# A change to a kernel

A Trainium2 kernel in raw Bass. Each change is traced through the code before it is run; then its result is given, and at the end why.

## The inputs

From the reference program:

~~~python
kernel_name = 'mk_seq_preln_d2_jaxref_r8_c53f82'
~~~

The reference program's inputs, by name, type and shape:

~~~text
L0_attn_x: float32 [2, 1024, 256]
L0_attn_Wq: float32 [256, 256]
L0_attn_Wk: float32 [256, 256]
L0_attn_Wv: float32 [256, 256]
L0_attn_Wo: float32 [256, 256]
L0_ffn_weight: float32 [256, 256]
L0_ffn_gamma: float32 [256]
L0_ffn_beta: float32 [256]
L0_ffn_ln_weight: float32 [256]
L0_ffn_ln_bias: float32 [256]
L1_attn_W_Q: float32 [16, 256, 128]
L1_attn_W_K: float32 [16, 256, 128]
L1_attn_W_V: float32 [16, 256, 128]
L1_attn_W_O: float32 [16, 128, 256]
L1_attn_b_Q: float32 [16, 128]
L1_attn_b_K: float32 [16, 128]
L1_attn_b_V: float32 [16, 128]
L1_attn_b_O: float32 [256]
L1_ffn_gate_weight: float32 [64, 256]
L1_ffn_Wg: float32 [64, 176, 256]
L1_ffn_Wu: float32 [64, 176, 256]
L1_ffn_Wd: float32 [64, 256, 176]
L1_ffn_Sg: float32 [352, 256]
L1_ffn_Su: float32 [352, 256]
L1_ffn_Sd: float32 [256, 352]
~~~

## The kernel

This version passes the check below. Parts that the changes do not touch are left out, as marked.

~~~python
from contextlib import ExitStack
import numpy as np
import concourse.bass as bass
from concourse import mybir
F32 = mybir.dt.float32
F16 = mybir.dt.float16
BF16 = mybir.dt.bfloat16
U32 = mybir.dt.uint32
ALU = mybir.AluOpType
ACT = mybir.ActivationFunctionType
AX = mybir.AxisListType
ds = bass.ds
P = 128
B, S, D = 2, 1024, 256
T = B * S
NT = T // P
BT = S // P
DC = D // P
# ... lines 19 to 23 left out
E, M, C = 64, 176, 96
MH = M // 2
K, NG, TG = 6, 8, 3
GS = E // NG
MS = 352
SM = [(m, min(P, MS - m)) for m in range(0, MS, P)]
NMS = len(SM)
NEG = -1e30
OOB = 65536
ZD = 24
def constants():
# ... lines 35 to 41 left out
    mask = np.where(np.arange(P)[:, None] >= np.arange(P)[None, :], 0.0, NEG).astype(np.float32)
    before = (np.arange(P)[:, None] < np.arange(P)[None, :]).astype(np.float32)
    iota = np.broadcast_to(np.arange(C, dtype=np.float32), (P, C))
    token = np.arange(T, dtype=np.float32).reshape(NT, P).T
    last = np.where(np.arange(P) == C - 1, OOB, -T).astype(np.float32)[:, None]
# ... lines 47 to 51 left out
def build(nc, t_in, out):
    g = Prog()
    with ExitStack() as ctx:
        def sb(name, shape, dt=F32, c=ctx):
            return c.enter_context(nc.sbuf_tensor(name, shape, dt))
        made = {}
        def sem(name):
            if name not in made:
                made[name] = ctx.enter_context(nc.semaphore(name))
            return made[name]
        g.sb, g.sem, g.t = sb, sem, t_in
        g.bank = [ctx.enter_context(nc.psum_tensor(f"bank{i}", [P, 2, 512], F32)) for i in range(4)]
        g.x = sb("x", [P, NT, D])
        g.identf = sb("identf", [P, P])
# ... lines 66 to 119 left out
def norm(nc, g, tag, kind, loads=None, pool_work=None):
# ... lines 121 to 125 left out
    s_kept = g.sem(f"{tag}_stored") if kind == "keep" else None
    with ExitStack() as c:
# ... lines 128 to 130 left out
        tmp = g.sb(f"{tag}_tmp", [P, 2, NT], F32, c)
        xn = g.xn if kind == "keep" else g.sb(f"{tag}_xnb", [P, NT, D], F32, c)
# ... lines 133 to 135 left out
        with nc.Block() as block:
            def evac(eng, p):
                eng.wait_ge(s_tr, N0 // 2 + p + 1)
                for c_ in range(DC):
                    src = g.bank[p % 2][:, 0, c_ * 256:(c_ + 1) * 256]
                    dst = g.xT[:, c_, p * 256:(p + 1) * 256]
# ... lines 142 to 147 left out
                    elif kind == "ffn":
                        ins = eng.activation(dst, src, ACT.Identity, bias=g.lnb[:, c_:c_ + 1],
                                             scale=g.lnw[:, c_:c_ + 1])
# ... lines 151 to 156 left out
                def chained(ins):
                    nonlocal n
                    n += 1
                    ins.then_inc(s_ch, 1)
                    dve.wait_ge(s_ch, n)
# ... lines 162 to 246 left out
def ffn_weights(g, c):
    s_in, s_scale, s_ab, s_all, s_sg = [g.sem(f"fw_{n}") for n in ("in", "scale", "absmax", "all", "sign")]
# ... lines 249 to 251 left out
    def loads(sp):
        sp.dma_start(w[:, :, :], g.t["ffn_w"].rearrange("(c p) n -> p c n", p=P)).then_inc(s_in, 16)
        sp.dma_start(gam[:, :], g.t["gamma"].partition_broadcast(P)).then_inc(s_in, 16)
        sp.dma_start(g.beta[:, :], g.t["beta"].partition_broadcast(P)).then_inc(s_in, 16)
        sp.dma_start(g.lnw[:, :], g.t["ln_w"]).then_inc(s_in, 16)
        sp.dma_start(g.lnb[:, :], g.t["ln_b"]).then_inc(s_in, 16)
        sp.wait_ge(s_in, 80)
# ... lines 259 to 272 left out
def l0_buffers(nc, g, c0, c):
# ... lines 274 to 277 left out
    g.xT = g.sb("xT0", [P, DC, T], F32, c)
    g.w0 = g.sb("wqkv0", [P, DC, 3 * D], F32, c)
    g.rope = g.sb("rope", [P, BT, 2, DH0], F32, c)
    s_in = g.sem("q0_in")
    def loads(sp):
        sp.dma_start(g.w0[:, :, :], g.t["wqkv0"].rearrange("(c p) n -> p c n", p=P)).then_inc(s_in, 16)
        sp.dma_start(g.rope[:, :, :, :], g.t["c_rope"]).then_inc(s_in, 16)
        sp.dma_start(g.wo0[:, :, :], g.t["wo0"].rearrange("(c p) n -> p c n", p=P)).then_inc(s_in, 16)
        sp.wait_ge(s_in, 48)
    return loads
def l0_qkv(nc, g, sign, absmax, all_reduce, scaled):
    w, rope = g.w0, g.rope
    s_mm, s_sw = g.sem("q0_mm"), g.sem("q0_scaled")
    s_rot, s_v, s_add, s_hi, s_lo = [g.sem(f"q0_{n}") for n in ("rot", "v", "add", "hi", "lo")]
    with ExitStack() as c:
        rot = [g.sb(f"rot{i}", [P, 2, 2 * D], F32, c) for i in range(2)]
        with nc.Block() as block:
# ... lines 295 to 343 left out
            def _(pool):
                all_reduce(pool)
                for t in range(NT):
                    pool.wait_ge(s_rot, t + 1)
                    r = rot[t % 2]
                    pool.tensor_tensor(r[:, 0, :], r[:, 0, :], r[:, 1, :], ALU.add).then_inc(s_add, 1)
            @block.scalar
            def _(act):
                sign(act)
                for t in range(NT):
                    act.wait_ge(s_mm, t + 1)
                    hs = slice(t // BT * H, (t // BT + 1) * H)
                    act.activation(g.v0[:, hs, t % BT, :], g.bank[2 + t % 2][:, 0, 0:D].rearrange(
                        "p (h d) -> p h d", d=DH0), ACT.Copy).then_inc(s_v, 1)
                    act.wait_ge(s_add, t + 1)
# ... lines 359 to 362 left out
def l0_attention(nc, g, w_begin, w_split, w_load, w_store):
# ... lines 364 to 381 left out
    ORDER = (0, 7, 1, 6, 2, 5, 3, 4)
    EARLY = 6
    with ExitStack() as c:
# ... lines 385 to 407 left out
        with nc.Block() as block:
            @block.gpsimd
            def _(pool):
# ... lines 411 to 418 left out
                def fetch(m):
# ... lines 420 to 423 left out
                    q, k, done = qh[m % 4], kh[m % 2], w_in[m % 2]
                    for a in range(2):
                        src = g.qk[:, m:m + 1, :, 0, :].rearrange("p o t d -> p (o t) d")
                        pool.tensor_copy(q[:, :, a * 2 * DH0:(a + 1) * 2 * DH0], src).then_inc(done, 1)
                        src = g.qk[:, m:m + 1, :, 1, a * DH0:(a + 1) * DH0].rearrange("p o t d -> p (o t) d")
                        dst = k[:, :, a * 2 * DH0:(a + 1) * 2 * DH0].rearrange("p t (r d) -> p t r d", r=2)
                        pool.tensor_copy(dst, src.unsqueeze(2).to_broadcast([P, BT, 2, DH0])).then_inc(done, 1)
                    pool.memset(q[:, :, MC:MC + 1], 0.0).then_inc(done, 1)
# ... lines 432 to 481 left out
            def max_scores(pe, t, m, s):
# ... lines 483 to 489 left out
                for c4 in range(-(-(i + 1) // 4)):
                    w_ = min(4, i + 1 - 4 * c4) * P
# ... lines 492 to 523 left out
            def _(pe):
                pe.nop().then_inc(pv_ready, 1)
# ... lines 526 to 529 left out
                def step(which, p, n, s, h, k):
# ... lines 531 to 537 left out
                    for c4 in range(-(-width // 512)):
                        w_ = min(512, width - c4 * 512)
# ... lines 540 to 563 left out
            def _(act):
                def zt_copy(q):
                    act.wait_ge(pv_ready, q + 2)
                    act.activation(zts[:, :], zT, ACT.Copy).then_inc(zt_out, 1)
# ... lines 568 to 582 left out
            def _(dve):
# ... lines 584 to 588 left out
                def z_out(q, n0):
# ... lines 590 to 593 left out
                    for h, groups in ((0, range(CH)), *((1, range(j, j + 1)) for j in range(CH))):
                        at = slice(groups[0], groups[-1] + 1)
                        q0 = CH - 1 - groups[0] if h else 0
                        dst = g.zl[:, ds(n0 + h, 1), q0 * 2 * DH0:(q0 + len(groups)) * 2 * DH0].rearrange(
# ... lines 598 to 618 left out
def l1_weights(g, c):
# ... lines 620 to 623 left out
    scale = g.sb("pw_scale", [P, 1], F32, c)
    s_in, s_split, s_set = [g.sem(f"pw_in{i}") for i in range(2)], g.sem("pw_split"), g.sem("pw_set")
# ... lines 626 to 628 left out
    def done(q):
        return 3 * min(q, H) + 2 * max(q - H, 0)
    def begin(pool):
        pool.memset(scale[:, :], float(DH1) ** -0.5).then_inc(s_set, 1)
        pool.wait_ge(s_set, 1)
    def split(pool, q):
        n, at = width(q), done(q)
        pool.wait_ge(s_in[q % 2], 16 * (q // 2 + 1))
        if q < H:
            wq = w[q % 2].rearrange("p (c n) -> p c n", c=DC)[:, :, 0:P]
            pool.tensor_tensor(wq, wq, scale[:, :].unsqueeze(2).to_broadcast([P, DC, P]), ALU.mult).then_inc(s_split, 1)
# ... lines 640 to 647 left out
    def load(sp, q):
        if q >= 2:
            sp.wait_ge(s_split, done(q - 1))
        src = g.t["wqkv1"][q].rearrange("p c n -> p (c n)") if q < H else \
            g.t["wo1"][:, 2 * (q - H):2 * (q - H) + 2, :].rearrange("p h n -> p (h n)")
        sp.dma_start(w[q % 2][:, 0:width(q)], src).then_inc(s_in[q % 2], 16)
    def store(sp, q):
        sp.wait_ge(s_split, done(q + 1))
# ... lines 656 to 659 left out
PSCALE = 32768.0
NCH = 6
def l1_fetch(g, eng, n, par, first):
    sem = g.sem("a1_w_first") if first else g.sem(f"a1_w{par}")
# ... lines 664 to 666 left out
def l1_attention(nc, g, b):
    PREP = {0: 0, 1: 1, 3: 2, 4: 3, 6: 4, 7: 5}
    NBUF = 4
    ORDER = (7, 0, 6, 1, 5, 2, 4, 3)
    blocks = [i + 1 for i in ORDER]
    s_ready, m_ready, e_ready, r_ready, p_hi, p_lo, v_done, g_ready, g_hi, g_lo, z_hi, z_lo, b_ready = \
        [g.sem(f"a1_{n}") for n in ("scores", "max", "exp", "inv", "p_hi", "p_lo", "values", "prep", "prep_hi",
# ... lines 674 to 690 left out
    with ExitStack() as c:
        probs = [g.sb(f"a1{b}_p{i}", [P, max(blocks[i::NBUF]) * P], F32, c) for i in range(NBUF)]
        parts = [g.sb(f"a1{b}_ph{i}", [P, 2 * max(blocks[i::NBUF]) * P], F16, c) for i in range(NBUF)]
        turned = [g.sb(f"a1{b}_pt{i}", [P, 2 * max(blocks[i::NBUF]), P], F16, c) for i in range(NBUF)]
# ... lines 695 to 727 left out
        def prep_hi(act, k, par, n):
# ... lines 729 to 734 left out
            else:
                act.activation(prep_dst(k, par, 0), G_ps[k % 2], ACT.Copy).then_inc(g_hi, 1)
# ... lines 737 to 756 left out
        with nc.Block() as block:
            @block.sync
            def _(sp):
                for n in range(N0, N0 + H):
                    for j in range(BT):
                        w_ = 2 * blocks[j] * P
# ... lines 763 to 765 left out
                        sp.dma_start_transpose(turned[j % NBUF][:, 0:2 * blocks[j], :],
                                               parts[j % NBUF][:, 0:w_]).then_inc(pt_in[j % NBUF], 16)
            @block.gpsimd
            def _(pool):
                def next_weights(n, par):
# ... lines 771 to 774 left out
                    pool.tensor_tensor(g.bias[par][:, :], g.bqk[:, ds(hb, 1), :].rearrange("p o q -> p (o q)"),
                                       g.bscale[:, :], ALU.mult).then_inc(b_ready, 1)
                    l1_fetch(g, pool, hb, par, False)
                def head(eng, n, par, which, more):
                    for j in range(BT):
# ... lines 780 to 782 left out
                        eng.tensor_tensor(rinv[:, par, j:j + 1], rinv[:, par, j:j + 1], g.pscale[:, :],
                                          ALU.mult).then_inc(r_ready, 1)
# ... lines 785 to 792 left out
            def _(pe):
# ... lines 794 to 801 left out
                def scores(eng, n, par, at_start, j):
# ... lines 803 to 809 left out
                    for c4 in range(-(-nb // 4)):
                        w_ = min(4, nb - 4 * c4) * P
# ... lines 812 to 821 left out
                def values(eng, nn, par, j, at_start):
                    slot, half, i = j % NBUF, j // 4, ORDER[j]
                    if j == 0:
                        eng.wait_ge(g_lo, nn * NCH + 6)
                    if j % 4 == 0 and not (at_start and j == 0):
                        eng.wait_ge(z_lo, nn * 2 + half)
                    eng.wait_ge(pt_in[slot], nn * 32 + (16 * half + 16))
# ... lines 829 to 837 left out
                def head(eng, n, par, which):
                    for j in steps(which):
# ... lines 840 to 851 left out
                        if (e := earlier(which, j, LAG)) is not None:
                            jj, before = e
# ... lines 854 to 857 left out
            def _(act):
                for k in range(NCH):
                    prep_hi(act, k, 0, N0)
                def head(eng, n, par, which):
                    for j in steps(which):
                        if (e := earlier(which, j, LAG + 1)) is not None and e[0] in (3, 7):
                            jj, before = e
                            nn = n - 1 if before else n
                            eng.wait_ge(v_done, nn * BT + (jj + 1))
                            eng.activation(z_dst(nn, jj // 4, 0), z_src, ACT.Copy,
                                           scale=1.0 / PSCALE).then_inc(z_hi, 1)
                        if (e := prep_due(which, j)) is not None:
                            k, before = e
                            prep_hi(eng, k, par if before else 1 - par, n if before else n + 1)
                        if j < BT:
# ... lines 873 to 875 left out
                            w_ = blocks[j] * P
# ... lines 877 to 879 left out
                        if (e := earlier(which, j, 1)) is not None:
                            jj, before = e
                            nn, p_ = (n - 1, 1 - par) if before else (n, par)
                            slot, w_ = jj % NBUF, blocks[jj] * P
                            eng.wait_ge(r_ready, nn * BT + (jj + 1))
                            if not (which == "first" and b == 0 and jj < NBUF):
                                eng.wait_ge(pt_in[slot], nn * 32 + 16 * (jj // 4))
                            eng.activation(parts[slot][:, 0:w_], probs[slot][:, 0:w_], ACT.Copy,
                                           scale=rinv[:, p_, jj:jj + 1]).then_inc(p_hi, 1)
                all_heads(act, head)
            @block.vector
            def _(dve):
                def maximum(eng, n, par, j):
                    eng.wait_ge(s_ready, n * BT + (j + 1))
                    eng.tensor_reduce(negm[:, par, j:j + 1], S_ps[j % 4][:, 0:blocks[j] * P],
                                      AX.X, ALU.max, negate=True).then_inc(m_ready, 1)
# ... lines 896 to 898 left out
                def head(eng, n, par, which):
                    for j in steps(which):
                        if (e := earlier(which, j, 1)) is not None:
                            jj, before = e
# ... lines 903 to 905 left out
                        if (e := earlier(which, j, LAG + 1)) is not None and e[0] in (3, 7):
                            jj, before = e
                            nn = n - 1 if before else n
                            half = jj // 4
                            eng.wait_ge(z_hi, nn * 2 + (half + 1))
# ... lines 911 to 917 left out
                        if (e := prep_due(which, j)) is not None:
                            k, before = e
                            prep_lo(eng, k, par if before else 1 - par, n if before else n + 1)
                        if (e := earlier(which, j, 2)) is not None:
                            jj, before = e
                            nn, p_ = (n - 1, 1 - par) if before else (n, par)
                            slot, w_ = jj % NBUF, blocks[jj] * P
                            eng.wait_ge(p_hi, nn * BT + (jj + 1))
                            eng.scalar_tensor_tensor(parts[slot][:, w_:2 * w_], probs[slot][:, 0:w_],
                                                     rinv[:, p_, jj:jj + 1], parts[slot][:, 0:w_],
                                                     ALU.mult, ALU.subtract).then_inc(p_lo, 1)
                all_heads(dve, head)
def proj_out1(nc, g, b):
    PARTS = [(0, 0), (0, 1), (1, 0)]
    s_mm, s_add, s_bo, s_bv, s_c = [g.sem(f"o1_{n}") for n in ("mm", "add", "bo", "bv_part", "const")]
    N0 = b * BT
    with nc.Block() as block:
        @block.tensor
        def _(pe):
# ... lines 937 to 944 left out
            for n in range(BT):
                if n >= 2:
                    pe.wait_ge(s_add, N0 + n - 1)
# ... lines 948 to 954 left out
        def _(dve):
            if b == 0:
# ... lines 957 to 960 left out
                dve.tensor_tensor(g.bo[:, :], g.bank[0][:, 0, 0:D], g.bo[:, :], ALU.add).then_inc(s_c, 1)
            for n in range(BT):
# ... lines 963 to 965 left out
                dve.tensor_tensor(g.x[:, t, :], g.bank[2 + n % 2][:, 0, 0:D], g.x[:, t, :],
                                  ALU.add).then_inc(s_add, 1)
                if n:
                    dve.wait_ge(s_add, N0 + n)
                    dve.bn_stats(g.stats[:, t - 1, :], g.x[:, t - 1, :])
            dve.wait_ge(s_add, N0 + BT)
            dve.bn_stats(g.stats[:, b * BT + BT - 1, :], g.x[:, b * BT + BT - 1, :])
        @block.gpsimd
        def _(pool):
            pool.wait_ge(s_c, 1)
            for n in range(BT):
                pool.tensor_tensor(g.x[:, b * BT + n, :], g.x[:, b * BT + n, :], g.bo[:, :],
                                   ALU.add).then_inc(s_bo, 1)
def proj_out0(nc, g):
    s_t, s_c, s_mm, s_add, s_z = [g.sem(f"o0_{n}") for n in ("turn", "copy", "mm", "add", "z")]
    with ExitStack() as c:
        g.z = g.sb("z0", [P, NT, D], F32, c)
        zT = [g.sb(f"o0_zT{i}", [P, DC, P], F32, c) for i in range(2)]
        with nc.Block() as block:
            @block.tensor
            def _(pe):
                def out(n):
                    pe.wait_ge(s_c, n + 1)
                    if n >= 2:
                        pe.wait_ge(s_add, n - 1)
# ... lines 991 to 1006 left out
            def _(dve):
                def add(n):
                    dve.wait_ge(s_mm, n + 1)
                    dve.tensor_tensor(g.x[:, n, :], g.bank[2 + n % 2][:, 0, 0:D], g.x[:, n, :],
                                      ALU.add).then_inc(s_add, 1)
                def row_stats(n):
                    dve.wait_ge(s_add, n + 1)
# ... lines 1014 to 1028 left out
            def _(act):
                for t in range(NT):
                    b0 = t // BT
                    src = g.zl[:, b0 * H:(b0 + 1) * H, (t % BT) * DH0:(t % BT + 1) * DH0]
                    act.activation(g.z[:, t, :].rearrange("p (h d) -> p h d", d=DH0), src,
                                   ACT.Copy).then_inc(s_z, 1)
def l0_ffn(nc, g):
    s_mm, s_bt, s_add = [g.sem(f"f0_{n}") for n in ("mm", "beta", "add")]
    with nc.Block() as block:
        @block.tensor
        def _(pe):
            for t in range(NT):
                if t >= 4:
                    pe.wait_ge(s_add, t - 3)
# ... lines 1043 to 1047 left out
        def _(pool):
            for t in range(NT):
                pool.tensor_tensor(g.x[:, t, :], g.x[:, t, :], g.beta[:, :], ALU.add).then_inc(s_bt, 1)
        @block.vector
        def _(dve):
            for t in range(NT):
                dve.wait_ge(s_mm, t + 1)
                dve.wait_ge(s_bt, t + 1)
                dve.tensor_tensor(g.x[:, t, :], g.bank[t % 4][:, 0, 0:D], g.x[:, t, :], ALU.add).then_inc(s_add, 1)
                if t:
                    dve.wait_ge(s_add, t)
                    dve.bn_stats(g.stats[:, t - 1, :], g.x[:, t - 1, :])
            dve.wait_ge(s_add, NT)
            dve.bn_stats(g.stats[:, NT - 1, :], g.x[:, NT - 1, :])
def l1_buffers(nc, g, c2):
# ... lines 1063 to 1074 left out
    s_in, s_set, s_wo, b_ready = g.sem("l1_in"), g.sem("l1_set"), g.sem("l1_wo"), g.sem("a1_bias")
    def loads(sp):
        for n in range(2):
            l1_fetch(g, sp, n, n, True)
        sp.dma_start(g.bqk[:, :, :], g.t["b_QK"]).then_inc(s_in, 16)
        sp.dma_start(g.bv[:, :], g.t["b_V"]).then_inc(s_in, 16)
        sp.dma_start(g.bo[:, :], g.t["b_O"].partition_broadcast(P)).then_inc(s_in, 16)
        for a in range(2):
            sp.dma_start(g.wo1p[a].rearrange("p h n -> p (h n)"), g.wo1h[a]).then_inc(s_wo, 16)
        sp.wait_ge(s_wo, 32)
    def scales(pool):
        pool.memset(g.bscale[:, 0:1], float(DH1) ** -0.5).then_inc(s_set, 1)
        pool.memset(g.bscale[:, 1:2], 1.0).then_inc(s_set, 1)
        pool.memset(g.pscale[:, :], PSCALE).then_inc(s_set, 1)
        pool.wait_ge(s_set, 3)
        pool.wait_ge(s_in, 48)
        for n in range(2):
            pool.tensor_tensor(g.bias[n][:, :], g.bqk[:, n, :], g.bscale[:, :], ALU.mult).then_inc(b_ready, 1)
    return loads, scales
XB = 16
XG = 4
XP = 10
def moe(nc, g, out):
    with ExitStack() as c:
        g.xT = g.sb("xT1", [P, DC, T], F32, c)
        g.wk = g.sb("wk", [P, NT, 8], F32, c)
# ... lines 1101 to 1109 stand in the diff
            with ExitStack() as c3:
                router(nc, g, c3)
# ... lines 1112 to 1177 stand in the diff
            for t in range(NT):
                for c_ in range(DC):
                    ins = pe.matmul(logits[:, t, :], g.xT[:, c_, t * P:(t + 1) * P], gate[:, c_, :],
                                    start=(c_ == 0), stop=(c_ == DC - 1))
            ins.then_inc(s_lg, 1)
            pe.wait_ge(s_w, 16 + 16 * NMS)
            def gate_up(n):
                q, m = gu_steps[n]
                m0, w_ = SM[m]
                if n >= 2:
                    pe.wait_ge(s_h, n - 1)
                for half in range(2):
                    for c_ in range(DC):
                        ins = pe.matmul(g.bank[2 + half][0:w_, n % 2, :],
                                        sgu[:, c_, half * MS + m0:half * MS + m0 + w_],
                                        g.xT[:, c_, q * 512:(q + 1) * 512],
                                        start=(c_ == 0), stop=(c_ == DC - 1))
                ins.then_inc(s_gu, 1)
            for n in range(len(gu_steps)):
                gate_up(n)
            pe.wait_ge(s_m, 1)
            for half in range(2):
                pe.matmul(g.bank[1][:, half, :], beforeb[:, :],
                          mask[:, half * 8:half * 8 + 8, :].rearrange("p t e -> p (t e)"), start=True, stop=False)
# ... lines 1202 to 1241 stand in the diff
            act.activation(sc[:, :, :], tmp[:, :, :], ACT.Exp).then_inc(s_ex, 1)
            for n in range(len(gu_steps)):
                act.wait_ge(s_gu, n + 1)
                if n >= 2:
# ... lines 1246 to 1255 stand in the diff
            def chained(ins):
                nonlocal n
# ... lines 1258 to 1266 stand in the diff
                while done < upto:
# ... lines 1268 to 1280 stand in the diff
            dve.tensor_tensor(tmp[:, :, :], logits, mx.unsqueeze(2).to_broadcast([P, NT, E]),
                              ALU.subtract).then_inc(s_ex, 1)
            dve.wait_ge(s_ex, 2)
            chained(dve.tensor_reduce(rs, sc[:, :, :], AX.X, ALU.add))
            chained(dve.reciprocal(rs, rs))
            chained(dve.tensor_tensor(sc[:, :, :], sc[:, :, :], rs.unsqueeze(2).to_broadcast([P, NT, E]), ALU.mult))
            shared(2)
            chained(dve.tensor_reduce(gmx[:, :, :], sc.rearrange("p t (a b) -> p t a b", b=GS), AX.X, ALU.max))
            for t in range(NT):
                ins = dve.max(g8[:, t, :], gmx[:, t, :])
            chained(ins)
            for t in range(NT):
                ins = dve.max_index(gi[:, t, :], g8[:, t, :], gmx[:, t, :])
            chained(ins)
            chained(dve.tensor_copy(gif[:, :, :], gi[:, :, :]))
            gid = iota[:, 0:NG].unsqueeze(1).to_broadcast([P, NT, NG])
            for k in range(TG):
                chained(dve.tensor_tensor(gmask[:, min(k, 1)], gid, gif[:, :, k:k + 1].to_broadcast([P, NT, NG]),
                                          ALU.is_equal))
                if k:
                    chained(dve.tensor_tensor(gmask[:, 0], gmask[:, 0], gmask[:, 1], ALU.add))
            chained(dve.tensor_tensor(msc.rearrange("p t (a b) -> p (t a) b", b=GS),
                                      sc.rearrange("p t (a b) -> p (t a) b", b=GS),
                                      gmask[:, 0].rearrange("p t a -> p (t a)").unsqueeze(2).to_broadcast(
                                          [P, NT * NG, GS]), ALU.mult))
            shared(4)
            for t in range(NT):
                ins = dve.max(g.wk[:, t, :], msc[:, t, :])
            chained(ins)
# ... lines 1310 to 1320 stand in the diff
                shared(7 + k)
            for t in range(NT):
                chained(dve.tensor_tensor(cm[:, t + 1, :], cm[:, t, :], mask[:, t, :], ALU.add))
            dve.nop().then_inc(s_m, 1)
# ... lines 1325 to 1348 stand in the diff
            chained(dve.scalar_tensor_tensor(dtmp[:, 0, :], picked[:, 1, :], float(T), dtmp[:, 0, :],
                                             ALU.mult, ALU.add))
            chained(dve.tensor_scalar(dtmp[:, 1, :], picked[:, 1, :], 0.5, float(OOB), ALU.is_lt, ALU.mult))
# ... lines 1352 to 1369 stand in the diff
    g.wd += [g.sb(f"wd{i}", [MH, 2, D], F32, c) for i in range(XP, XB)]
    rows = [g.sb(f"x_rows{i}", [C, XG, D], F32, c) for i in range(XB // XG)]
    xeT = [g.sb(f"x_T{i}", [P, 2, DC, C], F32, c) for i in range(2)]
    sg = [g.sb(f"x_sg{i}", [MH, 2, C], F32, c) for i in range(2)]
    h = [g.sb(f"x_h{i}", [MH, 2, C], F32, c) for i in range(2)]
    orow = [g.sb(f"x_o{i}", [C, XG, D], F32, c) for i in range(XB // XG)]
    NR = XB // XG
    s_row = [g.sem(f"x_row{i}") for i in range(NR)]
    s_out = [g.sem(f"x_out{i}") for i in range(NR)]
    s_t, s_tc, s_gu, s_sil, s_h, s_dn, s_o = [g.sem(f"x_{n}") for n in ("t", "tc", "gu", "silu", "h", "down", "o")]
# ... lines 1380 to 1385 stand in the diff
            for e in range(XP, XB):
                sp.dma_start(g.wgu[e][:, :, :], g.t["wgu"][e]).then_inc(g.s_wgu[e // 2], 16)
                sp.dma_start(g.wd[e][:, :, :], g.t["wd"][e]).then_inc(g.s_wgu[e // 2], 16)
            with sp.Fori(1, E // XB) as i:
                for s in range(XB):
                    sp.wait_ge(s_dn, i * XB + (s - XB + 3))
                    sp.dma_start(g.wgu[s][:, :, :], g.t["wgu"][ds(i * XB + s, 1), :, :, :].rearrange(
                        "o p c n -> (o p) c n")).then_inc(g.s_wgu[s // 2], 16)
                    sp.dma_start(g.wd[s][:, :, :], g.t["wd"][ds(i * XB + s, 1), :, :, :].rearrange(
                        "o p c n -> (o p) c n")).then_inc(g.s_wgu[s // 2], 16)
        @block.gpsimd
        def _(pool):
            def gather(e):
                pool.indirect_dma_start(out=rows[e % XB // XG][:, e % XG, :], out_offset=None, in_=g.xrows,
                                        in_offset=bass.IndirectOffsetOnAxis(ap=g.src[:, e:e + 1], axis=0),
                                        bounds_check=T - 1, oob_is_err=False).then_inc(s_row[e % XB // XG], 16)
            for e in range(XB):
                gather(e)
            for e in range(E):
                pool.wait_ge(s_o, e + 3)
                pool.indirect_dma_start(out=g.krows, out_offset=bass.IndirectOffsetOnAxis(
                    ap=g.dst[:, e:e + 1], axis=0), in_=orow[e % XB // XG][:, e % XG, :], in_offset=None,
                    bounds_check=K * T - 1, oob_is_err=False).then_inc(s_scat[e % XB // XG], 16)
                if e >= XG and e % XG == 2:
                    done = e // XG - 1
                    pool.wait_ge(s_scat[done % NR], ROWS_IN * (done // NR + 1))
                    pool.nop().then_inc(s_free, 1)
# ... lines 1413 to 1418 left out
        def _(pe):
            def turn_pair(p_num, s):
                if s % XG == 0:
                    pe.wait_ge(s_row[s // XG], p_num * (2 * ROWS_IN // XB) + (ROWS_IN - ROWS_IN * s // XB))
                pe.wait_ge(s_tc, p_num + 1)
                b_ = g.bank[0][:, (s // 2) % 2, :]
                for a in range(2):
                    for c_ in range(DC):
                        o = (a * DC + c_) * C
                        ins = pe.transpose(b_[:, o:o + C], rows[s // XG][:, (s + a) % XG, c_ * P:(c_ + 1) * P],
                                           g.identf[0:C, 0:C])
                ins.then_inc(s_t, 1)
            def gu(e, s, half_e):
                pe.wait_ge(s_tc, half_e + 3)
                pe.wait_ge(g.s_wgu[s // 2], e * (64 // XB) + (64 - 64 // XB * s))
                pe.wait_ge(s_h, e + 1)
                b_ = g.bank[1][0:MH, s % 2, :]
                for m in range(4):
                    for c_ in range(DC):
                        ins = pe.matmul(b_[:, m * C:(m + 1) * C], g.wgu[s][:, c_, m * MH:(m + 1) * MH],
                                        xeT[(s // 2) % 2][:, s % 2, c_, :], start=(c_ == 0), stop=(c_ == DC - 1))
                ins.then_inc(s_gu, 1)
            def down(e, s):
                pe.wait_ge(s_h, e + 3)
                pe.wait_ge(s_o, e + 1)
                for m in range(2):
                    ins = pe.matmul(g.bank[2][0:C, s % 2, 0:D], h[s % 2][:, m, :], g.wd[s][:, m, :],
                                    start=(m == 0), stop=(m == 1))
# ... lines 1447 to 1454 stand in the diff
                        turn_pair(i * (XB // 2) + (s // 2 + 1), (s + 2) % XB)
                    if more or s + 1 < XB:
                        gu(i * XB + (s + 1), (s + 1) % XB, i * (XB // 2) + (s + 1) // 2)
                    down(i * XB + s, s)
# ... lines 1459 to 1466 stand in the diff
                    if s % 2 == 0 and (more or s + 2 < XB):
                        step_turn(i * (XB // 2) + (s // 2 + 1), (s + 2) % XB)
                    if more or s + 1 < XB:
                        step_expert(i * XB + (s + 1), (s + 1) % XB)
                    step_down(i, i * XB + s, s)
            with eng.Fori(0, E // XB - 1) as i:
                one_pass(i, True)
            one_pass(E // XB - 1, False)
        @block.scalar
        def _(act):
            act.nop().then_inc(s_o, 2)
            for i in range(NR):
                act.nop().then_inc(s_out[i], 16)
            act.nop().then_inc(s_free, NR)
            def silu(e, s):
                act.wait_ge(s_gu, e + 5)
                act.wait_ge(s_h, e + 1)
                act.activation(sg[s % 2][:, :, :], g.bank[1][0:MH, s % 2, 0:2 * C].rearrange(
                    "p (m c) -> p m c", c=C), ACT.Silu).then_inc(s_sil, 1)
            def out_rows(i, e, s):
                act.wait_ge(s_dn, e + 3)
                if s % XG == 0:
                    act.wait_ge(s_out[s // XG], i * 16 + 16)
                    act.wait_ge(s_free, i * NR + (s // XG + 1))
                act.activation(orow[s // XG][:, s % XG, :], g.bank[2][0:C, s % 2, 0:D], ACT.Copy).then_inc(s_o, 1)
                if s % XG == XG - 1:
# ... lines 1493 to 1499 stand in the diff
        def _(dve):
            dve.nop().then_inc(s_tc, 2)
            dve.nop().then_inc(s_h, 2)
            def turned(p_num, s):
                dve.wait_ge(s_t, p_num + 1)
                dve.wait_ge(s_gu, p_num * 2 + 2)
                dve.tensor_copy(xeT[(s // 2) % 2].rearrange("p a c n -> p (a c n)"),
                                g.bank[0][:, (s // 2) % 2, 0:2 * DC * C]).then_inc(s_tc, 1)
            def product(e, s):
                dve.wait_ge(s_sil, e + 1)
# ... lines 1510 to 1516 stand in the diff
    last = g.sb("c_last", [E, D], F32, c)
    s_g = [g.sem(f"c_load{i}") for i in range(NB)]
    s_acc, s_st, s_l, s_mm = g.sem("c_acc"), g.sem("c_store"), g.sem("c_last"), g.sem("c_mm")
    ov = out.rearrange("b (n p) d -> p (b n) d", p=P)
    kv = g.krows.rearrange("(k n p) d -> p n k d", n=NT, p=P)
    STEPS = K + 1
    with nc.Block() as block:
        @block.scalar
        def _(act):
            act.dma_start(last[:, :], g.lrows).then_inc(s_l, 16)
            for t in range(NT):
                if t >= NB:
                    act.wait_ge(s_acc, STEPS * ((t - NB) // 2 * 2 + 2))
# ... lines 1530 to 1539 left out
        def _(dve):
            for t0 in range(0, NT, 2):
                for t in (t0, t0 + 1):
                    dve.wait_ge(s_g[t % NB], 16 * (t // NB + 1))
                for k in range(STEPS):
                    for a, t in enumerate((t0, t0 + 1)):
                        if k:
                            dve.wait_ge(s_acc, STEPS * t0 + 2 * k + a - 1)
# ... lines 1548 to 1598 left out
~~~

## The check

Each version is built for the chip and then run in the instruction-level simulator with its race detector on. The run must end, and the outputs must be finite and agree with the reference within bounds. A version can fail by a data race, a semaphore race, a deadlock, NaN or inf, wrong values, a read of memory that it has not written, or a refusal by the build. The simulator fills memory that was never written with NaN and refuses most reads of bytes that still belong to an earlier tile. The race detector takes semaphore waits and drains, with what follows from them, as order. Queue order serves between TensorE's matmuls and transposes, except in the row-tile case below; on another engine it does not order a compute instruction's write after an earlier compute instruction's read, whatever the distance. It also counts as data races, when nothing orders them, two engines on one PSUM bank and 32-partition quadrant, reads included; two matmuls from different row tiles of one tiling mode into one bank and quadrant; and two Pool instructions in which different Q7 cores both read or both write the same 16 partitions, the cores being counted from each operand's start partition. A wait on an engine's compute instruction covers its earlier compute instructions. Most reads of SBUF or PSUM bytes last written under another tensor's name are refused, padding included.

## Change 1, to the kernel above

~~~diff
--- before.py
+++ after.py
@@ -1101,9 +1101,10 @@
         g.src = g.sb("src", [C, E], U32, c)
         g.dst = g.sb("dst", [C, E], U32, c)
         g.wovT = g.sb("wovT", [E, T], F32, c)
+        consts = router_constants(g, c)
         with ExitStack() as c1:
             g.xn = g.sb("xn", [P, NT, D], F32, c)
-            norm(nc, g, "n3", "keep")
+            norm(nc, g, "n3", "keep", consts)
         with ExitStack() as c2:
             g.wgu = [g.sb(f"wgu{i}", [P, DC, 2 * M], F32, c2) for i in range(XP)]
             g.wd = [g.sb(f"wd{i}", [MH, 2, D], F32, c2) for i in range(XP)]
@@ -1112,66 +1113,89 @@
             experts(nc, g, c2)
         with ExitStack() as c4:
             combine(nc, g, c4, out)
+SHARED_AT = {**{t: (3, t // 2, t % 2) for t in range(4)}, **{t: (2, t // 2 - 2, t % 2) for t in range(4, 8)},
+             **{t: (1, t // 2 - 4, t % 2) for t in range(8, 12)}, **{t: (3, t // 2 - 6, t % 2) for t in range(12, 16)}}
+LATE = 12
+def shared_bank(g, t):
+    b_, half, side = SHARED_AT[t]
+    return g.bank[b_][:, half, side * D:(side + 1) * D]
+def shared_down(g, pe, t, hT, t0):
+    for m in range(NMS):
+        w_ = SM[m][1]
+        ins = pe.matmul(shared_bank(g, t), hT[0:w_, m, (t - t0) * P:(t - t0 + 1) * P], g.sd[0:w_, m, :],
+                        start=(m == 0), stop=(m == NMS - 1))
+    return ins
+def router_constants(g, c):
+    g.gate = g.sb("gate", [P, DC, E], F32, c)
+    g.before = g.sb("before", [P, P], F32, c)
+    g.iota = g.sb("iota", [P, C], F32, c)
+    g.token = g.sb("token", [P, NT], F32, c)
+    g.last = g.sb("last", [P, 1], F32, c)
+    g.sd = g.sb("sd", [P, NMS, D], F32, c)
+    g.hL = g.sb("shared_h_late", [P, NMS, T - LATE * P], F32, c)
+    g.sc = g.sb("scores", [P, NT, E], F32, c)
+    g.mask = g.sb("mask", [P, NT, E], BF16, c)
+    g.over = g.sb("over", [P, NT, E], BF16, c)
+    s_in = g.sem("r_in")
+    def loads(sp):
+        sp.dma_start(g.gate[:, :, :], g.t["gate"].rearrange("(c p) n -> p c n", p=P)).then_inc(s_in, 16)
+        sp.dma_start(g.before[:, :], g.t["c_before"]).then_inc(s_in, 16)
+        sp.dma_start(g.iota[:, :], g.t["c_iota"]).then_inc(s_in, 16)
+        sp.dma_start(g.token[:, :], g.t["c_token"]).then_inc(s_in, 16)
+        sp.dma_start(g.last[:, :], g.t["c_last"]).then_inc(s_in, 16)
+    return loads
 def router(nc, g, c):
-    gate = g.sb("gate", [P, DC, E], F32, c)
+    gate, before, iota, token, last, sc, mask, over = g.gate, g.before, g.iota, g.token, g.last, g.sc, g.mask, g.over
+    NEH = 3
     sgu = g.sb("sgu", [P, DC, 2 * MS], F32, c)
-    sd = g.sb("sd", [P, NMS, D], F32, c)
-    before = g.sb("before", [P, P], F32, c)
     beforeb = g.sb("beforeb", [P, P], BF16, c)
     onesb = g.sb("onesb", [P, P], BF16, c)
-    iota = g.sb("iota", [P, C], F32, c)
-    token = g.sb("token", [P, NT], F32, c)
-    last = g.sb("last", [P, 1], F32, c)
+    iotab = g.sb("iotab", [P, C], BF16, c)
     ph = [g.sb(f"at_slot{i}", [P, NT, C], F16, c) for i in range(2)]
-    eh = [g.sb(f"at_expert{i}", [P, NT, 2, E], F16, c) for i in range(2)]
+    eh = [g.sb(f"at_expert{i}", [P, NT, 2, E], F16, c) for i in range(NEH)]
     dtmp = g.sb("d_tmp", [C, 2, E], F32, c)
-    sc = g.sb("scores", [P, NT, E], F32, c)
     msc = g.sb("masked_scores", [P, NT, E], F32, c)
     tmp = g.sb("r_tmp", [P, NT, E], F32, c)
-    slot = g.sb("slot", [P, NT, E], F32, c)
+    tmpb = g.sb("r_tmpb", [P, NT, E], BF16, c)
+    slot = g.sb("slot", [P, NT, E], BF16, c)
     oh = g.sb("onehot", [P, K, NT, E], BF16, c)
-    mask = g.sb("mask", [P, NT, E], BF16, c)
     cm = g.sb("cumulated", [P, NT + 1, E], BF16, c)
     small = g.sb("r_small", [P, 4, NT], F32, c)
     gmx = g.sb("gmx", [P, NT, NG], F32, c)
     g8 = g.sb("g8", [P, NT, 8], F32, c)
     gi = g.sb("gi", [P, NT, 8], U32, c)
     gif = g.sb("gif", [P, NT, 8], F32, c)
+    gib = g.sb("gib", [P, NT, 8], BF16, c)
     gmask = g.sb("gmask", [P, 2, NT, NG], F32, c)
     cnt = g.sb("cnt", [P, E], F32, c)
-    v = g.sb("v", [P, K, NT], F32, c)
-    hT = g.sb("shared_h", [P, NMS, T], F32, c)
+    v = g.sb("v", [P, K, NT], BF16, c)
+    hT = g.sb("shared_h", [P, NMS, LATE * P], F32, c)
     sg = [g.sb(f"shared_g{i}", [P, 512], F32, c) for i in range(2)]
     s_in, s_ch, s_lg, s_ex, s_m, s_pos, s_w = [g.sem(f"r_{n}") for n in
                                               ("in", "chain", "logits", "exp", "mask", "pos", "weights")]
-    s_gu, s_sil, s_h, s_dn, s_add = [g.sem(f"r_{n}") for n in ("gu", "silu", "h", "down", "add")]
-    s_oh, s_eh, s_ph, s_used, s_sel, s_wov, s_wt, s_we = [g.sem(f"r_{n}") for n in
-                                                         ("onehot", "at_expert", "at_slot", "used", "selected",
-                                                          "wov", "wov_turned", "wov_evac")]
+    s_gu, s_sil, s_h = [g.sem(f"r_{n}") for n in ("gu", "silu", "h")]
+    s_oh, s_eh, s_ph, s_used, s_slot = [g.sem(f"r_{n}") for n in
+                                        ("onehot", "at_expert", "at_slot", "used", "slot")]
     g.s_wgu = [g.sem(f"x_wgu{i}") for i in range(XB // 2)]
     picked = g.bank[0][0:C, 1, 0:2 * E].rearrange("p (a e) -> p a e", a=2)
     logits = g.bank[0].rearrange("p a n -> p (a n)").rearrange("p (t e) -> p t e", e=E)
     pos = g.bank[1].rearrange("p a n -> p (a n)").rearrange("p (t e) -> p t e", e=E)
     count = g.bank[0][:, 0, 0:E]
     NQ = T // 512
-    def down_bank(t):
-        return g.bank[2 + t % 2][:, t // 2 % 2, 0:D]
+    def h_place(n):
+        q, m = gu_steps[n]
+        w_ = SM[m][1]
+        return g.hL[0:w_, m, :] if q == NQ - 1 else hT[0:w_, m, q * 512:(q + 1) * 512]
+    gu_steps = [(q, m) for q in range(NQ) for m in range(NMS)]
     with nc.Block() as block:
         @block.sync
         def _(sp):
-            for dst, name in ((gate, "gate"), ):
-                sp.dma_start(dst[:, :, :], g.t[name].rearrange("(c p) n -> p c n", p=P)).then_inc(s_in, 16)
-            sp.dma_start(before[:, :], g.t["c_before"]).then_inc(s_in, 16)
-            sp.dma_start(iota[:, :], g.t["c_iota"]).then_inc(s_in, 16)
-            sp.dma_start(token[:, :], g.t["c_token"]).then_inc(s_in, 16)
-            sp.dma_start(last[:, :], g.t["c_last"]).then_inc(s_in, 16)
             sp.dma_start(sgu[:, :, :], g.t["sgu"]).then_inc(s_w, 16)
             for i, (m, w_) in enumerate(SM):
-                sp.dma_start(sd[0:w_, i, :], g.t["sd"][m:m + w_, :]).then_inc(s_w, 16)
+                sp.dma_start(g.sd[0:w_, i, :], g.t["sd"][m:m + w_, :]).then_inc(s_w, 16)
             for e in range(XP):
                 sp.dma_start(g.wgu[e][:, :, :], g.t["wgu"][e]).then_inc(g.s_wgu[e // 2], 16)
                 sp.dma_start(g.wd[e][:, :, :], g.t["wd"][e]).then_inc(g.s_wgu[e // 2], 16)
-        gu_steps = [(q, m) for q in range(NQ) for m in range(NMS)]
         @block.tensor
         def _(pe):
             pe.wait_ge(s_in, 80)
@@ -1202,40 +1226,20 @@
                 pe.matmul(g.bank[1][:, half, :], onesb[:, :],
                           cm[:, half * 8:half * 8 + 8, :].rearrange("p t e -> p (t e)"), start=False, stop=True)
             pe.matmul(count, onesb[:, :], cm[:, NT, :], start=True, stop=True).then_inc(s_pos, 1)
-            def shared_down(t):
-                if t == 0:
-                    pe.wait_ge(s_h, len(gu_steps))
-                if t >= 4:
-                    pe.wait_ge(s_add, t - 3)
-                for m in range(NMS):
-                    w_ = SM[m][1]
-                    ins = pe.matmul(down_bank(t), hT[0:w_, m, t * P:(t + 1) * P], sd[0:w_, m, :],
-                                    start=(m == 0), stop=(m == NMS - 1))
-                ins.then_inc(s_dn, 1)
-            shared_down(0)
-            shared_down(1)
-            pe.wait_ge(s_wov, 1)
-            for q in range(NQ):
-                if q >= 2:
-                    pe.wait_ge(s_we, q - 1)
-                for j in range(4):
-                    ins = pe.transpose(g.bank[2 + q % 2][0:E, 1, j * P:(j + 1) * P], msc[:, 4 * q + j, :],
-                                       g.identf[:, :])
-                ins.then_inc(s_wt, 1)
+            pe.wait_ge(s_h, len(gu_steps))
+            for t in range(8):
+                shared_down(g, pe, t, hT, 0)
+            pe.wait_ge(s_slot, 1)
             for k in range(K):
-                if k == 0:
-                    pe.wait_ge(s_we, NQ)
-                shared_down(2 * k + 2)
-                shared_down(2 * k + 3)
-                pe.wait_ge(s_eh, 2 * k + 2)
+                if k < LATE - 8:
+                    shared_down(g, pe, 8 + k, hT, 0)
+                pe.wait_ge(s_eh, k + 1)
                 pe.wait_ge(s_ph, k + 1)
                 for t in range(NT):
                     ins = pe.matmul(g.bank[0][0:C, 1, 0:2 * E], ph[k % 2][:, t, :],
-                                    eh[k % 2][:, t, :, :].rearrange("p a e -> p (a e)"),
+                                    eh[k % NEH][:, t, :, :].rearrange("p a e -> p (a e)"),
                                     start=(k == 0 and t == 0), stop=(k == K - 1 and t == NT - 1))
                 ins.then_inc(s_used, 1)
-            for t in range(2 * K + 2, NT):
-                shared_down(t)
         @block.scalar
         def _(act):
             act.wait_ge(s_ex, 1)
@@ -1246,10 +1250,14 @@
                     act.wait_ge(s_h, n - 1)
                 w_ = SM[gu_steps[n][1]][1]
                 act.activation(sg[n % 2][0:w_, :], g.bank[2][0:w_, n % 2, :], ACT.Silu).then_inc(s_sil, 1)
-            for q in range(NQ):
-                act.wait_ge(s_wt, q + 1)
-                act.activation(g.wovT[:, q * 512:(q + 1) * 512], g.bank[2 + q % 2][0:E, 1, :],
-                               ACT.Copy).then_inc(s_we, 1)
+            for k in range(K):
+                act.wait_ge(s_oh, k + 1)
+                if k >= NEH:
+                    act.wait_ge(s_used, k - NEH + 1)
+                act.activation(eh[k % NEH][:, :, 1, :], oh[:, k], ACT.Copy, scale=float(k + 1))
+                for t in range(NT):
+                    ins = act.activation(eh[k % NEH][:, t, 0, :], oh[:, k, t, :], ACT.Copy, scale=token[:, t:t + 1])
+                ins.then_inc(s_eh, 1)
         @block.vector
         def _(dve):
             n = 0
@@ -1258,9 +1266,6 @@
                 n += 1
                 ins.then_inc(s_ch, 1)
                 dve.wait_ge(s_ch, n)
-            def shared_sum(t):
-                dve.wait_ge(s_dn, t + 1)
-                dve.tensor_tensor(g.x[:, t, :], down_bank(t), g.x[:, t, :], ALU.add).then_inc(s_add, 1)
             done = 0
             def shared(upto):
                 nonlocal done
@@ -1268,13 +1273,14 @@
                     q, m = gu_steps[done]
                     dve.wait_ge(s_sil, done + 1)
                     w_ = SM[m][1]
-                    dve.tensor_tensor(hT[0:w_, m, q * 512:(q + 1) * 512], g.bank[3][0:w_, done % 2, :],
+                    dve.tensor_tensor(h_place(done), g.bank[3][0:w_, done % 2, :],
                                       sg[done % 2][0:w_, :], ALU.mult).then_inc(s_h, 1)
                     done += 1
             dve.wait_ge(s_in, 80)
             chained(dve.tensor_copy(beforeb[:, :], before[:, :]))
             chained(dve.memset(onesb[:, :], 1.0))
             chained(dve.memset(cm[:, 0, :], 0.0))
+            chained(dve.tensor_copy(iotab[:, :], iota[:, :]))
             dve.wait_ge(s_lg, 1)
             mx, rs = small[:, 0, :], small[:, 1, :]
             chained(dve.tensor_reduce(mx, logits, AX.X, ALU.max))
@@ -1310,11 +1316,11 @@
             for t in range(NT):
                 ins = dve.max_index(gi[:, t, :], g.wk[:, t, :], msc[:, t, :])
             chained(ins)
-            chained(dve.tensor_copy(gif[:, :, :], gi[:, :, :]))
+            chained(dve.tensor_copy(gib[:, :, :], gi[:, :, :]))
             shared(6)
-            eid = iota[:, 0:E].unsqueeze(1).to_broadcast([P, NT, E])
+            eid = iotab[:, 0:E].unsqueeze(1).to_broadcast([P, NT, E])
             for k in range(K):
-                chained(dve.tensor_tensor(oh[:, k], eid, gif[:, :, k:k + 1].to_broadcast([P, NT, E]), ALU.is_equal))
+                chained(dve.tensor_tensor(oh[:, k], eid, gib[:, :, k:k + 1].to_broadcast([P, NT, E]), ALU.is_equal))
                 dve.nop().then_inc(s_oh, 1)
                 if k:
                     chained(dve.tensor_tensor(mask[:, :, :], oh[:, 0] if k == 1 else mask[:, :, :], oh[:, k], ALU.add))
@@ -1325,24 +1331,20 @@
             shared(len(gu_steps))
             dve.wait_ge(s_pos, 1)
             chained(dve.tensor_scalar(cnt[:, :], count, -1.0, None, ALU.add))
-            chained(dve.scalar_tensor_tensor(msc[:, :, :], pos, C - 1.5, mask[:, :, :], ALU.is_gt, ALU.mult))
-            chained(dve.tensor_tensor(msc[:, :, :], msc[:, :, :], sc[:, :, :], ALU.mult))
-            dve.nop().then_inc(s_wov, 1)
-            chained(dve.tensor_tensor(tmp[:, :, :], pos, cnt[:, :].unsqueeze(1).to_broadcast([P, NT, E]),
+            chained(dve.tensor_tensor(tmpb[:, :, :], pos, cnt[:, :].unsqueeze(1).to_broadcast([P, NT, E]),
                                       ALU.not_equal))
-            chained(dve.tensor_scalar(slot[:, :, :], pos, C - 1.5, float(OOB), ALU.is_gt, ALU.mult))
-            chained(dve.tensor_tensor(tmp[:, :, :], tmp[:, :, :], slot[:, :, :], ALU.mult))
+            chained(dve.tensor_scalar(over[:, :, :], pos, C - 1.5, float(OOB), ALU.is_gt, ALU.mult))
+            chained(dve.tensor_tensor(tmpb[:, :, :], tmpb[:, :, :], over[:, :, :], ALU.mult))
             chained(dve.tensor_scalar(slot[:, :, :], pos, float(C - 1), None, ALU.min))
-            chained(dve.tensor_tensor(slot[:, :, :], slot[:, :, :], tmp[:, :, :], ALU.add))
+            dve.nop().then_inc(s_slot, 1)
+            chained(dve.tensor_tensor(slot[:, :, :], slot[:, :, :], tmpb[:, :, :], ALU.add))
             for k in range(K):
-                chained(dve.tensor_tensor(tmp[:, :, :], slot[:, :, :], oh[:, k], ALU.mult))
-                chained(dve.tensor_reduce(v[:, k, :], tmp[:, :, :], AX.X, ALU.add))
+                chained(dve.tensor_tensor(tmpb[:, :, :], slot[:, :, :], oh[:, k], ALU.mult))
+                chained(dve.tensor_reduce(v[:, k, :], tmpb[:, :, :], AX.X, ALU.max))
                 if k >= 2:
                     dve.wait_ge(s_used, k - 1)
-                dve.tensor_tensor(ph[k % 2][:, :, :], iota[:, :].unsqueeze(1).to_broadcast([P, NT, C]),
+                dve.tensor_tensor(ph[k % 2][:, :, :], iotab[:, :].unsqueeze(1).to_broadcast([P, NT, C]),
                                   v[:, k, :].unsqueeze(2).to_broadcast([P, NT, C]), ALU.is_equal).then_inc(s_ph, 1)
-                shared_sum(2 * k)
-                shared_sum(2 * k + 1)
             dve.wait_ge(s_used, K)
             dve.tensor_copy(g.src[:, :], picked[:, 0, :])
             chained(dve.tensor_copy(dtmp[:, 0, :], picked[:, 0, :]))
@@ -1352,18 +1354,8 @@
             chained(dve.scalar_tensor_tensor(dtmp[:, 0, :], dtmp[:, 1, :], last[0:C, 0:1], dtmp[:, 0, :],
                                              ALU.add, ALU.add))
             chained(dve.tensor_copy(g.dst[:, :], dtmp[:, 0, :]))
-            for t in range(2 * K, NT):
-                shared_sum(t)
         @block.gpsimd
         def _(pool):
-            pool.wait_ge(s_in, 80)
-            for k in range(K):
-                pool.wait_ge(s_oh, k + 1)
-                if k >= 2:
-                    pool.wait_ge(s_used, k - 1)
-                pool.tensor_tensor(eh[k % 2][:, :, 0, :], oh[:, k], token[:, :].unsqueeze(2).to_broadcast(
-                    [P, NT, E]), ALU.mult).then_inc(s_eh, 1)
-                pool.tensor_scalar(eh[k % 2][:, :, 1, :], oh[:, k], float(k + 1), None, ALU.mult).then_inc(s_eh, 1)
             pool.wait_ge(g.s_zero, 16 * ZD)
 def experts(nc, g, c):
     g.wgu += [g.sb(f"wgu{i}", [P, DC, 2 * M], F32, c) for i in range(XP, XB)]
@@ -1380,6 +1372,11 @@
     ROWS_IN = XG * 16
     s_scat = [g.sem(f"x_scatter{i}") for i in range(NR)]
     s_free = g.sem("x_out_free")
+    s_dl, s_add, s_wov, s_wt, s_we = [g.sem(f"r_{n}") for n in
+                                      ("down", "add", "overflow", "wov_turned", "wov_evac")]
+    ADDS = (0, 1, 2, 3, 8, 9, 10, 11, 4, 5, 6, 7, 12, 13, 14, 15)
+    NQ = T // 512
+    wov = g.xT[:, 0, 0:NT * E].rearrange("p (t e) -> p t e", e=E)
     with nc.Block() as block:
         @block.sync
         def _(sp):
@@ -1447,8 +1444,21 @@
                 ins.then_inc(s_dn, 1)
             pe.nop().then_inc(s_gu, 4)
             pe.nop().then_inc(s_dn, 2)
+            for t in range(LATE, NT):
+                pe.wait_ge(s_add, t - LATE + 1)
+                shared_down(g, pe, t, g.hL, LATE).then_inc(s_dl, 1)
             turn_pair(0, 0)
+            pe.wait_ge(s_add, LATE)
             gu(0, 0, 0)
+            pe.wait_ge(s_add, NT)
+            pe.wait_ge(s_wov, 2)
+            for q in range(NQ):
+                if q >= 2:
+                    pe.wait_ge(s_we, q - 1)
+                for j in range(4):
+                    ins = pe.transpose(g.bank[3][0:E, q % 2, j * P:(j + 1) * P], wov[:, 4 * q + j, :],
+                                       g.identf[:, :])
+                ins.then_inc(s_wt, 1)
             def one_pass(i, more):
                 for s in range(XB):
                     if s % 2 == 0 and (more or s + 2 < XB):
@@ -1459,8 +1469,9 @@
             with pe.Fori(0, E // XB - 1) as i:
                 one_pass(i, True)
             one_pass(E // XB - 1, False)
-        def walk(eng, step_turn, step_expert, step_down):
+        def walk(eng, step_turn, step_expert, step_down, between):
             step_turn(0, 0)
+            between()
             step_expert(0, 0)
             def one_pass(i, more):
                 for s in range(XB):
@@ -1493,7 +1504,12 @@
                     act.wait_ge(s_o, e + 3)
                     act.dma_start(g.lrows[ds(e - (XG - 1), XG), :].rearrange("(o e) d -> o e d", o=1),
                                   orow[s // XG][C - 1:C, :, :]).then_inc(s_out[s // XG], 16)
-            walk(act, lambda p_num, s: None, silu, out_rows)
+            def turned_overflow():
+                for q in range(NQ):
+                    act.wait_ge(s_wt, q + 1)
+                    act.activation(g.wovT[:, q * 512:(q + 1) * 512], g.bank[3][0:E, q % 2, :],
+                                   ACT.Copy).then_inc(s_we, 1)
+            walk(act, lambda p_num, s: None, silu, out_rows, turned_overflow)
             for i in range(NR):
                 act.wait_ge(s_out[i], 16 * (E // XB) + 16)
         @block.vector
@@ -1510,7 +1526,16 @@
                 dve.wait_ge(s_dn, e + 1)
                 dve.tensor_tensor(h[s % 2][:, :, :], g.bank[1][0:MH, s % 2, 2 * C:4 * C].rearrange(
                     "p (m c) -> p m c", c=C), sg[s % 2][:, :, :], ALU.mult).then_inc(s_h, 1)
-            walk(dve, turned, product, lambda i, e, s: None)
+            def overflow():
+                dve.scalar_tensor_tensor(wov, g.over[:, :, :], 1.0 / OOB, g.mask[:, :, :],
+                                         ALU.mult, ALU.mult).then_inc(s_wov, 1)
+                dve.wait_ge(s_wov, 1)
+                dve.tensor_tensor(wov, wov, g.sc[:, :, :], ALU.mult).then_inc(s_wov, 1)
+            for n, t in enumerate(ADDS):
+                if t >= LATE:
+                    dve.wait_ge(s_dl, t - LATE + 1)
+                dve.tensor_tensor(g.x[:, t, :], shared_bank(g, t), g.x[:, t, :], ALU.add).then_inc(s_add, 1)
+            walk(dve, turned, product, lambda i, e, s: None, overflow)
 def combine(nc, g, c, out):
     NB = 8
     rows = [g.sb(f"c_rows{i}", [P, K, D], F32, c) for i in range(NB)]
~~~

### Trace

1. Hunks in order.
- moe: `router_constants` allocates gate, before, iota, token, last, sd, hL, sc, mask and over in `c`. Its loads go to `norm(..., "keep", consts)` on semaphore r_in.
- Helpers: `SHARED_AT` maps tile t to (tensor, half, side) and `LATE = 12`. `shared_down` has no waits and no increment.
- router tiles: NEH=3 `eh` buffers, iotab, gib, tmpb, bf16 slot and v, and hT cut to 1536 columns. `h_place` sends q=3 to hL.
- router sync: the constant loads leave it.
- router PE: tiles 0..7 run after s_h, tiles 8..11 run in the k loop after s_slot, and the wov transposes leave.
- router ACT: it now builds `eh`. The wov evacuation leaves.
- router DVE: bf16 one-hots, slot arithmetic and a max reduce. `shared_sum` leaves.
- router Pool: the `eh` work leaves.
- experts PE: tiles 12..15, waits on s_add, then wov transposes in bank[3].
- experts ACT and DVE: `turned_overflow`, `overflow`, and sixteen adds in `ADDS` order.

2. Constants. Five loads of 16 give 80, which PE and DVE still await with `wait_ge(s_in, 80)`. ACT reads token only after `s_oh`, which DVE raises after its own wait on 80. The call of `loads` inside norm is in left-out lines. The new `c` tiles take 512+512+384+64+4+3072+6144+4096+2048+2048, about 18.9 kB per partition. The printed router tiles with ten expert weights come to about 127 kB. With xT, x, wovT and the small tiles, the printed total is about 188 kB against roughly 213 kB usable. Other persistent tiles are partly left out, so the total cannot be closed, but net growth in router is only about 6 kB.

3. h_place. There are 12 steps (q,m). For q=0..2 the columns end at 1536, which is hT's width. q=3 writes hL, 512 wide. Tiles 0..11 read hT up to 12*128=1536. Tiles 12..15 read hL at (t-12)*128, up to 512. For m=2 only 96 partitions are written and only `0:w_` are read. Writer and reader agree.

4. eh on ACT. At k=0,1,2 there is no s_used wait. k=3 waits s_used≥1, when PE has finished eh[0]. k=5 waits ≥3. PE waits `s_eh, k + 1`, raised on the last of 17 activations, and that wait covers the earlier ones. Token values up to 2047 are exact in fp16, as are the factors 1..6. Could ACT, PE and DVE wait in a ring? ACT at k=3 needs s_used 1, which needs s_eh 1 and s_ph 1. DVE makes ph[0] with no s_used wait. No ring forms.

5. bf16 arithmetic. iotab holds 0..95 and gib holds 0..63, all exact. `over` is 0 or 65536, exact. slot is min(pos,95), plus 65536 for dropped rows. That sum rounds to 65536 in bf16 and still matches no iota value. A max over one nonzero candidate and zeros equals the old sum, because slot is nonnegative. The overflow weight is `over/65536 * mask * sc`, the same as before. Each in-place step is `chained`.

6. PSUM in router. Tiles 0..3 go to bank[3] and 4..7 to bank[2], after `s_h` reaches 12. That count comes from DVE multiplies, each behind an s_sil wait, so ACT's reads of bank[2] and DVE's reads of bank[3] are over. Tiles 8..11 go to bank[1], which holds `pos`. Its last read is the min into slot, chained before `dve.nop().then_inc(s_slot, 1)`. PE waits for that. The picks use half 1 of bank[0], while `count` sits in half 0, another 2 KiB bank. Two tiles share one bank by side: the second `start` clears has_written bits but leaves data, and the first group is already closed. Values survive.

7. experts, first trips. `shared_bank(12)` is bank[3][:, 0, 0:256] and `shared_bank(13)` is bank[3][:, 0, 256:512]. Tiles 14 and 15 are the two sides of half 1. Each half is 512 fp32, exactly one 2 KiB bank. PE does `pe.wait_ge(s_add, t - LATE + 1)`, so t=12 needs s_add≥1. DVE's adds 0 and 1 read sides 0 and 1 of bank[3] half 0. Does s_add≥1 keep PE out of DVE's way? It proves only that add 0 is finished. Add 1, which reads bank[3][:, 0, 256:512], is issued right behind it with no wait at all. Matmul 12 writes bank[3][:, 0, 0:256] across all 128 partitions. The columns are disjoint but the bank and all four quadrants are the same. The Trainium skill, in "PSUM — Partial Sum Buffer", says engines collide by bank and quadrant even at disjoint columns, and the check counts this as a data race.

8. Could another wait order them? Before t=12, PE has only nops in this block, and `s_add` is its sole link to DVE. DVE waits for s_dl only at t≥12. Add 1 has no wait on PE. Nothing orders matmul 12 against add 1. The pair at t=14 repeats this: s_add≥3 covers add 2, while add 3 reads the other side of half 1.

9. The reverse direction: DVE at t=12 waits s_dl≥1, while matmul 13 into the same bank needs only s_add≥2. Add 12 and matmul 13 are also unordered, and likewise add 14 and matmul 15.

10. Remaining places. gu(0) writes bank[1] after s_add≥12, and ADDS puts 8..11 in positions 5 to 8, so those reads are over. bank[3] transposes come after s_add 16 and s_wov 2. q=2 waits s_we≥1 and q=3 waits ≥2, which matches the two halves. DVE reaches `overflow` after `turned`, which needs s_t 1 from turn_pair, issued before PE's waits. gu(0) needs s_tc 3, which DVE gives first. No deadlock appears. wov overwrites xT, last read by router's matmuls in the previous block.

11. Weighing. Numerics, slot reuse and wait counts trace clean. The first fault met is the unordered pair of matmul 12 and add 1 on one PSUM bank, present on every run because add 0's increment releases both. A data race on a PSUM bank is forecast.

Verdict before the run: it fails with a data race (chance of passing: 4 in 100).

### Result

The version failed with a data race.

~~~text
PsumBankConflict: PSUM bank conflict (core 0): PE WRITE(bank3) and the earlier DVE READ(bank3) both use PSUM bank 6, partitions 0-31, and nothing orders them: the earlier instruction is DVE instruction #1957 and engine PE is only synchronized with DVE instructions through #1956.
Prior Instruction I-12325 : DVE TensorTensor out=[dt.float32@x_set+256:[[4096, 128], [1, 256]]] in=[dt.float32@bank3_set+256:[[1024, 128], [1, 256]], dt.float32@x_set+256:[[4096, 128], [1, 256]]] op=AluOpType.add  update:S[r_add]++1
Current Instruction I-11282 :  PE Matmult wait:S[r_add]>=1 out=[dt.float32@bank3_set:[[1024, 128], [1, 256]]] in=[dt.float32@sd_set:[[768, 128], [1, 256]], dt.float32@shared_h_late_set:[[1536, 128], [1, 128]]] start_tensor_calc=True stop_tensor_calc=False tile_size=(128, 128) tile_position=(0, 0) 
~~~

## Trying a fix

Steps 7 and 8 found it: `r_add>=1` orders PE only through DVE #1956, so add 1 (#1957, bank3+256) can meet matmul 12 on PSUM bank 6. A repair can wait by bank pair in both directions; the paired `s_dl` count then orders step 9's reverse race.

~~~diff
--- before.py
+++ after.py
@@ -1446,5 +1446,5 @@
             pe.nop().then_inc(s_dn, 2)
             for t in range(LATE, NT):
-                pe.wait_ge(s_add, t - LATE + 1)
+                pe.wait_ge(s_add, (t - LATE) // 2 * 2 + 2)
                 shared_down(g, pe, t, g.hL, LATE).then_inc(s_dl, 1)
             turn_pair(0, 0)
@@ -1534,5 +1534,5 @@
             for n, t in enumerate(ADDS):
                 if t >= LATE:
-                    dve.wait_ge(s_dl, t - LATE + 1)
+                    dve.wait_ge(s_dl, (t - LATE) // 2 * 2 + 2)
                 dve.tensor_tensor(g.x[:, t, :], shared_bank(g, t), g.x[:, t, :], ALU.add).then_inc(s_add, 1)
             walk(dve, turned, product, lambda i, e, s: None, overflow)
~~~

PE now waits for counts 2, 2, 4, 4, and DVE does the same on `s_dl`. Adds 0 to 3 precede the late matmuls of their bank, and both matmuls of a bank precede its late adds. No ring forms, because the first twelve adds need no PE signal and matmuls 12 to 15 need only four of them. No space changes. A later race or a wrong value in the overflow path could still show. Chance of passing: 86 in 100.

The patched version passed the check.

The pass confirms that waiting by bank pair removes the reported conflict; the patched version was not run on a chip. The patch cures the fault: every access it orders shares a bank with one it must not meet, so only the unsafe overlap is given up. The repeated waits at t=13 and t=15 add nothing. The `s_dl` hunk closes step 9's pairs by the code, but no run tested it alone. No other place to mend appears in the printed lines.

## Why change 1 failed

The deciding rule is in the check and in the Trainium skill's page "PSUM — Partial Sum Buffer": two engines conflict by bank and 32-partition quadrant, whichever columns they touch.

Before the change, `down_bank` gave four consecutive tiles a bank each, and `pe.wait_ge(s_add, t - 3)` covered the previous tile's reader in that bank.

A chip is exposed too: by the same page, overlap of a TensorE write and a VectorE read raises `PSUM_COLLISION`, and the read mostly returns wrong data. Whether the two overlap depends on timing.

The trace in hindsight. The forecast was right, by the real cause; step 7 decided it.

Step 11 is false in "add 0's increment releases both": it releases matmul 12 only. Add 1 waits on nothing, as step 7 itself says. Its "wait counts trace clean" is false too: the counts on `s_add` and `s_dl` are what the patch changed.

Step 5's "Each in-place step is `chained`" does not hold for the step on `wov` in `overflow`, which is ordered by `dve.wait_ge(s_wov, 1)` instead. Step 10's "issued before PE's waits" holds only for the waits that follow `turn_pair(0, 0)`: the four waits on `s_add` at t=12 to 15 come before it. They end without it, so its finding of no deadlock stands.

Step 9's reverse pairs (add 12 against matmul 13, add 14 against matmul 15) follow from the code but were not reported. The patched version orders them, and step 8's pair at t=14 too. Step 2 leaned on left-out lines for the call of `loads` and for the space total. The patched version, which keeps both and the bf16 slots, settles those doubts for the simulator.

To carry over. When a change packs several tiles' matmul outputs into one 2 KiB PSUM bank and the same 32-partition quadrants, check that each write by one engine there is ordered, one way or the other, with each access of another engine, those to the neighbouring tile's columns included, since a per-tile count can leave the neighbour unordered.
